# Transformer block: routed low-rank feed-forward layers around causal multi-head attention

A Trainium2 kernel in raw Bass, and a series of changes to it. Each change is traced through the code, then its result is given.

The 4096 tokens are handled in 8 chunks of 512, and each chunk passes a routed low-rank feed-forward layer, causal attention with normalised queries and keys, an output projection and a second feed-forward layer. One list, `ORDER`, fixes the sequence of steps, and every engine walks it and does its own share, with semaphores between the engines. The matmul operands of the feed-forward layers, of the projections and of the scores are split into two fp16 parts. In the turn and turnin steps an operand is transposed either by `pe.transpose` through a PSUM bank or, where `by_queue` is true, by a transposing DMA from rows kept in `area`. The buffers `area[0]` and `area[2]` hold normalised rows, split rows, `h4` and `hT` in turn.

## The inputs

The reference program's inputs, by name, type and shape:

~~~text
L0_attn_x: float32 [1, 4096, 256]
L0_attn_Wk: float32 [256, 256]
L0_attn_Wq: float32 [256, 256]
L0_attn_Wv: float32 [256, 256]
L0_attn_Wo: float32 [256, 256]
L0_attn_bo: float32 [256]
L0_attn_kln_g: float32 [16]
L0_attn_kln_b: float32 [16]
L0_attn_qln_g: float32 [16]
L0_attn_qln_b: float32 [16]
L0_ffn_base_W: float32 [256, 256]
L0_ffn_base_b: float32 [256]
L0_ffn_shared_A: float32 [16, 256]
L0_ffn_shared_B: float32 [256, 16]
L0_ffn_routed_A: float32 [6, 16, 256]
L0_ffn_routed_B: float32 [6, 256, 16]
L0_ffn_router_W: float32 [6, 256]
L0_ffn_router_b: float32 [6]
~~~

## The kernel

This version passes the check below. Parts that the changes do not touch are left out, as marked.

~~~python
import concourse.bass as bass
from concourse import mybir
from contextlib import ExitStack
import itertools
import math
F32 = mybir.dt.float32
F16 = mybir.dt.float16
BF16 = mybir.dt.bfloat16
I32 = mybir.dt.int32
ALU = mybir.AluOpType
ACTF = mybir.ActivationFunctionType
AX = mybir.AxisListType
T, D = 4096, 256
P = 128
NT = T // P
NH, HS = 16, 16
NE, R = 6, 16
NR = (NE + 1) * R
NA = NR + NE
EPS = 1e-5
CH = 512
NC = T // CH
TC = CH // P
GH = 4
NG = NH // GH
HEAD = [h // 8 * 8 + h % 4 * 2 + h % 8 // 4 for h in range(NH)]
VL = HS + 1
HR = 64
PARTS = (0, 0, 1), (0, 1, 0)
SH = 3 * HS
SHIFT = 256.0
NEG = -1e30
SAFE = 60.0
SCALE = float(D) ** -0.25
SLOTS = 3
LONG = 3
QUEUED_FRONT, QUEUED_PREPARE, QUEUED_BACK = 1, 1, NC - 1
RING = 5
XS = 4
ACC, SIDE = 6, 7
START_BANKS = (7, 5, 4, 3)
END_BANKS = (7, 0, 1, 2, 3, 4, 5)
NW = 7
BLOCKS = (0, 2, 1, 3)
FETCH = 8 * 16
FLAG_STEPS = 11
MAGIC = float(0x5F3759DF)
LOG2E = 1.4426950408889634
LN2 = 0.6931471805599453
def attention_units():
    units, batches = [], []
    for c in range(NC):
        d = TC * c
        for g in range(NG):
# ... lines 55 to 66 left out
UNITS, BATCHES = attention_units()
NU = len(UNITS)
BATCH_OF = {u: b for b, batch in enumerate(BATCHES) for u in batch[2]}
UNIT0 = [min(u for u in range(NU) if UNITS[u][0] == c) for c in range(NC)] + [NU]
GROUP_UNITS = {(c, g): [u for u in range(NU) if UNITS[u][:2] == (c, g)] for c in range(NC) for g in range(NG)}
MASKED = [sum(UNITS[v][3] is not None for v in range(u + 1)) for u in range(NU)]
GROUP_END = {b: NG * batch[0] + batch[1] for b, batch in enumerate(BATCHES) if batch[5]}
LAST_BATCH = {k: b for b, k in GROUP_END.items()}
def by_queue(stage, n):
    if stage in ("turn0", "turnin0"):
        return (n[0] if stage == "turn0" else n) >= QUEUED_FRONT
    if stage == "turn1":
        return n[0] >= QUEUED_PREPARE
    return stage in ("turn2", "turnin1") and (n[0] if stage == "turn2" else n) < QUEUED_BACK
def front(f, ln, c):
    yield 1.7, f"moments{ln}", (c, 0)
# ... lines 83 to 95 left out
    yield 1.5, f"weigh{f}", c
    yield 1.5, f"turnin{f}", c
    for a in range(2):
        yield 2.5, f"outer{f}", (c, a)
# ... lines 100 to 124 left out
def output(c):
    if c < NC - 1:
        yield 1.5, "turnout", (c, 0)
    for stage, a in (("turnout", 1), ("projout", 0), ("projout", 1)):
        yield 1.5, stage, (c, a)
def back(c):
    yield from front(1, 2, c)
    yield 0, "load", c + XS
def side_work(c):
    if c + 1 < NC:
        taken = PRELUDE.count("p") - len(list(prepare(0))) if c == 0 else 0
        yield "prep", list(itertools.chain(front(0, 0, c + 1) if c >= LONG else (), prepare(c + 1)))[taken:]
    if c + 2 <= LONG:
        taken = PRELUDE.count("f") - 2 * len(list(front(0, 0, 0))) if c == 0 else 0
        yield "ff", list(front(0, 0, c + 2))[taken:]
    if c >= 1:
        yield "out", list(output(c - 1))
    behind = [c - 2] if 2 <= c < NC - 1 else [c - 2, c - 1] if c == NC - 1 else []
    if behind:
        yield "back", list(itertools.chain(*map(back, behind)))
def startup():
    after = {("scale0", (0, 1)): [("sizes", 0)], ("turn0", (0, 1)): [("weight", 0)], ("route0", (0, 2)): [("weight", 1), ("weight", 2)],
             ("turnin0", 0): [("sizes", 1)], ("outer0", (0, 1)): [("weight", 3), ("weight", 4), ("weight", 5), ("weight", 6)]}
    for _, stage, n in front(0, 0, 0):
        yield stage, n
        yield from after.get((stage, n), [])
PRELUDE = (
    "ffwffwffwffwffwffwwfffppfppffppfppwppppfpwpppffpppfpfppfpppfppppfpppfpppfpppqpppffppppfqppqpfppfpppp"
    "pq"
)
PLACES = {
        (0, "prep"): (0, 3, 5, 9, 9, 9, 24, 27, 36, 42),
        (0, "ff"): (7, 26, 30, 32, 35, 46, 49, 53),
        (1, "prep"): (4, 4, 5, 6, 12, 18, 22, 24, 30, 30, 32, 35, 42, 42, 42, 48, 49, 53, 61, 65, 68, 74, 79, 90, 91, 95, 102, 102, 102, 112, 135,
        145),
        (1, "ff"): (13, 22, 32, 33, 36, 51, 57, 58, 59, 91, 98, 129, 139, 152),
        (1, "out"): (25, 34, 62, 80),
        (2, "prep"): (0, 12, 14, 23, 23, 29, 48, 58, 58, 60, 63, 66, 66, 68, 79, 82, 82, 111, 111, 116, 120, 120, 120, 138, 142, 151, 155, 158, 168,
        201, 231, 244),
        (2, "out"): (13, 34, 46, 48),
        (2, "back"): (56, 59, 61, 65, 75, 103, 127, 135, 137, 141, 150, 150, 190, 191, 194),
        (3, "prep"): (26, 26, 33, 42, 46, 53, 70, 79, 79, 82, 85, 90, 99, 105, 105, 132, 140, 163, 163, 175, 183, 184, 192, 192, 193, 204, 204, 204,
        210, 210, 210, 216, 222, 222, 222, 242, 251, 263, 263, 280, 280, 284, 284, 295, 321, 337),
        (3, "out"): (5, 18, 30, 35),
        (3, "back"): (42, 43, 56, 58, 82, 129, 146, 159, 197, 209, 209, 234, 244, 271, 337),
        (4, "prep"): (39, 39, 48, 54, 54, 66, 82, 120, 124, 129, 135, 139, 152, 163, 168, 181, 181, 181, 183, 188, 202, 206, 225, 225, 233, 233, 234,
        248, 250, 252, 256, 256, 268, 289, 292, 308, 316, 316, 316, 323, 325, 336, 362, 375, 423, 435),
        (4, "out"): (15, 22, 29, 40),
        (4, "back"): (60, 60, 86, 89, 101, 112, 121, 144, 222, 225, 285, 287, 299, 339, 428),
        (5, "prep"): (0, 12, 22, 22, 66, 77, 91, 96, 101, 101, 107, 114, 125, 139, 168, 168, 189, 189, 223, 235, 242, 253, 271, 275, 290, 299, 303,
        312, 326, 326, 340, 341, 346, 348, 352, 352, 355, 385, 395, 395, 395, 405, 434, 445, 462, 504),
        (5, "out"): (12, 13, 29, 46),
        (5, "back"): (50, 55, 80, 163, 167, 184, 202, 257, 273, 294, 368, 369, 410, 485, 502),
        (6, "prep"): (12, 12, 47, 56, 86, 98, 119, 120, 132, 132, 132, 143, 164, 190, 208, 240, 266, 266, 266, 278, 293, 300, 318, 323, 329, 347, 351,
        369, 369, 379, 381, 407, 411, 462, 473, 473, 474, 482, 485, 515, 515, 515, 521, 572, 609, 628),
        (6, "out"): (5, 28, 31, 62),
        (6, "back"): (75, 100, 100, 100, 132, 211, 233, 313, 320, 343, 343, 430, 452, 551, 559),
        (7, "out"): (34, 34, 38, 73),
        (7, "back"): (86, 90, 100, 102, 132, 155, 177, 183, 183, 212, 257, 257, 310, 370, 375, 403, 413, 441, 441, 441, 454, 543, 545, 549, 586, 656,
        659, 677, 714, 724),
}
def prelude():
    weights = [(0, "sizes", 0)] + [(0, "weight", k) for k in range(3)] + [(0, "sizes", 1)] + [(0, "weight", k) for k in range(3, NW)]
    chains = {"w": iter(weights), "f": itertools.chain.from_iterable(front(0, 0, c) for c in range(3)),
              "p": itertools.chain(prepare(0), prepare(1)), "q": ((0, "fetch", (0, g)) for g in range(NG))}
    for k in PRELUDE:
        _, stage, n = next(chains[k])
        yield stage, n
def schedule():
    yield from prelude()
    side = {}
    for c in range(NC):
        for name, items in side_work(c):
            for (_, stage, n), place in zip(items, PLACES[c, name], strict=True):
                side.setdefault(3 * UNIT0[c] + place, []).append((stage, n))
    yield "scores", 0
    yield "scores", 1
    values, groups, scored, split = [], [], set(), set()
    fetches = [(c, g) for c in range(1, NC) for g in range(NG)]
    def scores(u):
        yield "scores", u
        c, g = UNITS[u][:2]
        if u == GROUP_UNITS[c, g][-1]:
            scored.add((c, g))
    def fetch_ready():
        while fetches and (fetches[0][0] - 1, fetches[0][1]) in scored and (fetches[0][0], fetches[0][1] // 2) in split:
            yield "fetch", fetches.pop(0)
    def beside(place):
        for stage, n in side.get(place, []):
            yield stage, n
            if stage == "heads" and n[1] >= 2:
                split.add((n[0], n[1] - 2))
                yield from fetch_ready()
    for u in range(NU):
# ... lines 219 to 228 left out
        if groups and groups[0][0] <= u:
            k = groups.pop(0)[1]
            yield "divide", k
            if k == NG * (NC - 1) + 1:
                yield "turnout", (NC - 1, 0)
        yield from beside(3 * u + 1)
        while values and values[0][0] <= u:
# ... lines 236 to 246 left out
    for _, k in groups:
        yield "divide", k
    for _, stage, n in itertools.chain(output(NC - 1), back(NC - 1)):
        yield stage, n
ORDER = list(schedule())
def general_order(c):
    if c == 0:
        yield from startup()
    else:
        for _, stage, n in front(0, 0, c):
            yield stage, n
    for _, stage, n in prepare(c):
        yield stage, n
BANK_STAGES = ("sizes", "turn0", "turn1", "turn2", "inner0", "inner1", "turnin0", "turnin1", "outer0", "outer1", "qk", "value", "heads",
               "projout")
SPLIT_STAGES = ("turn0", "turn1", "turn2", "turnin0", "turnin1")
def on_scalar(stage, n):
    if stage == "turn0":
        return n[0] <= 3
    if stage == "turnin0":
        return n <= 3
    if stage in ("turn1", "value"):
        return n[0] <= 2
    if stage == "turn2":
        return n[0] == NC - 1
    if stage == "turnin1":
        return n == NC - 1
    return stage == "qk" and n // TC <= 2
class Step:
    def __init__(self, sem):
        self.sem, self.n = sem, 0
    def up(self):
        self.n += 1
        return self.sem, 1
    def at(self):
        return self.sem, self.n
class Pass:
    def __init__(self, name, semaphore, order, banks, scalar, x, x_in, fronts, free=None, queue=None):
        def s(q):
            return semaphore(f"{name}_{q}")
# ... lines 287 to 292 left out
        self.lg_ok, self.ex_ok = ([s(f"{q}{i}") for i in range(fronts)] for q in ("lg_ok", "ex_ok"))
        self.wt_ok = [s(f"wt_ok{i}") for i in range(fronts)]
        self.queue = queue if queue else lambda stage, n: False
        if queue:
            self.rows_ok, self.hrows_ok = [s(f"rows_ok{i}") for i in range(fronts + 1)], [s(f"hrows_ok{i}") for i in range(fronts)]
            self.turned = [[s(f"turned{i}_{a}") for a in range(2)] for i in range(fronts + 1)]
            self.hturned = [s(f"hturned{i}") for i in range(fronts)]
        self.hw_ok = [s(f"hw_ok{i}") for i in range(fronts)]
        self.sq_ok, self.ss_ok, self.norm_ok, self.high_ok, self.low_ok = (s(q) for q in ("sq_ok", "ss_ok", "norm_ok", "high_ok", "low_ok"))
        self.parts_out = [s(f"parts_out{b}") for b in range(4)]
# ... lines 303 to 306 left out
        for stage, n in order:
# ... lines 308 to 312 left out
            if parts and scalar(stage, n):
                self.high[stage, n] = (self.high_act, len(self.high) + 1)
            if stage in BANK_STAGES and not self.queue(stage, n):
                i = len(self.use)
                b = banks[i % len(banks)] if rotate else SIDE
# ... lines 318 to 321 left out
def heads(t_):
    return t_.rearrange("p (h c) -> p h c", c=HS)
def build(nc, ap, out, always_general=False):
    ctx = ExitStack()
    with ctx:
        def sb(name, shape, dt=F32):
            return ctx.enter_context(nc.sbuf_tensor(name, shape, dt))
        def semaphore(name):
            return ctx.enter_context(nc.semaphore(name))
        parts_d = nc.dram_tensor("parts_d", [2, 2, NH * HS, T], F16, kind="Internal").ap()
        shift_d = nc.dram_tensor("shift_d", [2, NH, T], F16, kind="Internal").ap()
        gains_d = nc.dram_tensor("gains_d", [4, P], F32, kind="Internal").ap()
# ... lines 334 to 340 left out
        raw_a = wraw[:, 0, 0, :]
        raw_b = wraw[:, 2, :, 0:NR + 1]
        xg = ring[:, NW * 2 * D:(NW + 2) * 2 * D].rearrange("p (n d) -> p n d", n=TC)
        GEN0 = (NW + 2) * 2 * D
# ... lines 345 to 349 left out
        xn = [q[:, 0:TC * D].rearrange("p (n d) -> p n d", n=TC) for q in area]
        h4 = [area[q][:, CH:CH + TC * (NR + 1)].rearrange("p (n c) -> p n c", n=TC) for q in (0, 2)]
        def low_half(q, i):
            return q[:, i * CH:(i + 1) * CH].bitcast(F16)
        def normed(K, ln, c, a):
            if ln != 1 and K.queue(f"turn{ln}", (c, a)):
                a = 0
            return xn[ln][:, 2 * a:2 * a + 2, :]
        def parts_rows(ln, a):
            return low_half(area[ln], 2 + a if ln == 1 else 1)
        def hrows(f):
            return low_half(area[2 * f], 0)
        def hT(K, f, c):
            return low_half(area[2 * f], 1 if K.queue(f"turnin{f}", c) else 0).rearrange("p (n s t) -> p n s t", n=TC, s=2)
        qn = area[1][:, :].rearrange("p (n c) -> p n c", n=TC)
        xnT = [sb(f"xnT{i}", [P, TC, 2, 2, P], F16) for i in range(3)]
# ... lines 366 to 382 left out
        aT = sb("aT", [P, 2, 2, NA], F16)
        bT = sb("bT", [NR + 1, 2, D], F16)
        qkT = sb("qkT", [P, 2, 2, 2 * D], F16)
        vT = sb("vT", [P, 2, 2, D], F16)
# ... lines 387 to 418 left out
        ps = ctx.enter_context(nc.psum_tensor("ps", [P, 8 * CH], F32))
        def bank(b, n=1):
            return ps[:, b * CH:(b + n) * CH]
        x_in = [semaphore(f"x_in{c}") for c in range(NC)]
        out_done = [semaphore(f"out_done{c}") for c in range(NC)]
        W_IN = [semaphore(f"w_in{k}") for k in range(NW)]
        W_NEED = [48, 16, 16 * 5, 16, 16, 16, 16]
        gains_in, rows_in, vec_in, gains_out = (semaphore(q) for q in ("gains_in", "rows_in", "vec_in", "gains_out"))
        sums_zero, sums_ok = semaphore("sums_zero"), semaphore("sums_ok")
        ones_in, shift_in = semaphore("ones_in"), semaphore("shift_in")
        const, zeroed, bnd = (semaphore(q) for q in ("const", "zeroed", "bnd"))
        gen_in, gen_mm, gen_max, gen_tr, gen_copy, gen_out = (semaphore(q) for q in (
            "gen_in", "gen_mm", "gen_max", "gen_tr", "gen_copy", "gen_out"))
        s_ok, exp_ok, mask_ok, pv, acc_read, bo_ok, att_ok = (semaphore(q) for q in (
            "s_ok", "exp_ok", "mask_ok", "pv", "acc_read", "bo_ok", "att_ok"))
        def att_parts(c):
            return xnT[1 if c == NC - 1 else 2]
        def x_main(c):
            return x_all[:, c % XS, :, :]
        main = Pass("m", semaphore, ORDER, START_BANKS, on_scalar, x_main, lambda c: (x_in[c], 16), 2, (exp_ok, NU), by_queue)
        gen = Pass("g", semaphore, [q for c in range(NC) for q in general_order(c)], (SIDE,), lambda *_: False, lambda c: xg,
                   lambda c: (gen_in, 16 * (c + 1)), 1)
        out_v = out[0].rearrange("(n p) d -> p n d", p=P)
        x_v = ap["x"][0].rearrange("(n p) d -> p n d", p=P)
        NCONST = 21
        gen_parts = {}
        GEN = {n: [(h, k, j0) for h in range(NH) for k, j0 in enumerate(range(0, (n + 1) * P, 4 * CH))] for n in range(NT)}
        GEN_AT = [sum(len(GEN[m]) for m in range(n)) for n in range(NT + 1)]
        block = ctx.enter_context(nc.Block())
        def weigh(e, K, f, c):
            e.wait_ge(*K.done[f"inner{f}", c])
            if K.queue(f"turnin{f}", c):
                e.memset(hrows(f).rearrange("p (m c) -> p m c", c=P)[:, :, NR + 1:P], 0.0).then_inc(K.hw_ok[f], 1)
            e.wait_ge(K.wt_ok[f], c + 1)
            e.tensor_copy(h4[f][:, :, NR:NR + 1], power[0][:, 6:7].unsqueeze(1).broadcast_to([P, TC, 1])).then_inc(K.hw_ok[f], 1)
            e.tensor_tensor(h4[f][:, :, 0:NR].rearrange("p n (e r) -> p n e r", r=R), h4[f][:, :, 0:NR].rearrange("p n (e r) -> p n e r", r=R),
                            wt[f][:, :, :].unsqueeze(3).broadcast_to([P, TC, NE + 1, R]), ALU.mult).then_inc(K.hw_ok[f], 1)
        def weighed(K, f, c):
            return sum(3 if K.queue(f"turnin{f}", m) else 2 for m in range(c + 1))
        def square(e, K, n):
            if n >= 1:
                e.wait_ge(K.ss_ok, n)
            if n >= TC and n % TC == 0:
                e.wait_ge(K.high_ok, n)
                e.wait_ge(K.low_ok, n)
            e.wait_ge(*K.done["qk", n])
            e.tensor_tensor(sq[:, :], qn[:, n % TC, :], qn[:, n % TC, :], ALU.mult).then_inc(K.sq_ok, 1)
        def low(e, K, c, b):
            k = TC * c + BLOCKS.index(b)
            e.wait_ge(K.high_ok, k + 1)
            e.tensor_tensor(split[:, 1, b, :], qT[k % 2][:, :], split[:, 0, b, :], ALU.subtract).then_inc(K.low_ok, 1)
        def weight_blocks(k):
            if k == 0:
                return [(raw_a[0:NA, ib * P:(ib + 1) * P], NA, P, ib * NA) for ib in range(2)]
            if k == 2:
                return [(raw_b[:, ob, :], P, NR + 1, ob * P) for ob in range(2)]
            return [(wraw[:, k, ob, ib * P:(ib + 1) * P], P, P, ib * D + ob * P) for ib in range(2) for ob in range(2)]
        def weight_target(k, part):
            b = bank(k % 3)
            if k == 0:
                return aT[:, part, :, :], b[:, 0:2 * NA].rearrange("p (a c) -> p a c", a=2)
            if k == 2:
                return bT[0:NR + 1, part, :], b[0:NR + 1, 0:D]
            dst = {1: baseT[:, part, :, :], 3: qkT[:, part, :, 0:D], 4: qkT[:, part, :, D:2 * D], 5: vT[:, part, :, :], 6: woT[:, part, :, :]}[k]
            return dst, b.rearrange("p (a c) -> p a c", a=2)
        def moved(K, stage, n, part=0):
            if stage in ("turn0", "turn1", "turn2"):
                c, a = n
                i = int(stage[-1])
                if K.queue(stage, n):
                    rows = parts_rows(i, a).rearrange("p (n s d) -> p n s d", n=2, s=2)
                    return rows[:, :, part, :], normed(K, i, c, a)
                return (xnT[i][:, 2 * a:2 * a + 2, part, :, :].rearrange("p n b t -> p b n t"),
                        bank(K.bank[stage, n]).rearrange("p (b n t) -> p b n t", b=2, n=2))
            if stage in ("turnin0", "turnin1"):
                f = int(stage[-1])
                if K.queue(stage, n):
                    return hrows(f).rearrange("p (n s c) -> p n s c", n=TC, s=2)[:, :, part, 0:NR + 1], h4[f]
                return hT(K, f, n)[0:NR + 1, :, part, :], bank(K.bank[stage, n])[0:NR + 1, :].rearrange("p (n t) -> p n t", n=TC)
            b = K.bank[stage, n]
            if stage == "qk":
                return qn[:, n % TC, :], bank(b)
            c, a = n
            n0 = c * TC + 2 * a
            return vf[:, n0:n0 + 2, :, 0:HS], bank(b).rearrange("p (n h c) -> p n h c", n=2, c=HS)
        def wait_rows(e, stage, n):
            if stage in ("turnin0", "turnin1"):
                e.wait_ge(main.hw_ok[int(stage[-1])], weighed(main, int(stage[-1]), n))
            else:
                c, a = n
                e.wait_ge(main.xn_ok[int(stage[-1])], 2 * c + a + 1)
                if a == 1 and stage != "turn1":
                    e.wait_ge(main.turned[int(stage[-1])][0], 16 * turns_before(stage, c + 1))
        def turns_before(stage, c):
            return sum(by_queue(stage, m if stage in ("turnin0", "turnin1") else (m, 0)) for m in range(c))
        @block.sync
        def _(sp):
            def load_x(c):
                sp.dma_start(x_main(c), x_v[:, c * TC:(c + 1) * TC, :]).then_inc(x_in[c], 16)
            def write_parts(K, c, b):
                k, t = TC * c + BLOCKS.index(b), slice(c * CH, (c + 1) * CH)
                sp.wait_ge(K.low_ok, k + 1)
                sp.dma_start(parts_d[:, b // 2, b % 2 * P:(b % 2 + 1) * P, t].rearrange("s p t -> p s t"), split[:, :, b, :]).then_inc(K.parts_out[b], 16)
                if b >= 2:
                    sp.wait_ge(K.parts_out[b], 16 * (c + 1))
                    rows = parts_d[:, 1, b % 2 * P:(b % 2 + 1) * P, t].rearrange("s (p e d) t -> s e d p t", p=4, e=2)
                    for e in range(2):
                        for i, s in enumerate(PARTS[1]):
                            sp.dma_start(keys[HR * e + HS * i:HR * e + HS * (i + 1), b % 2 * 4:b % 2 * 4 + 4, t], rows[s, e]).then_inc(K.k_in[c % len(K.k_in)][b % 2], 16)
            def turn_rows(K, ln, c, a):
# ... lines 529 to 536 left out
                if ln == 2:
                    sp.wait_ge(*K.done["projout", (min(c + 1, NC - 2), 1)])
                sp.dma_start_transpose(xnT[ln][:, 2 * a:2 * a + 2, :, :, :].rearrange("p n s b t -> p (n s b) t"), parts_rows(ln, a)).then_inc(K.turned[ln][a], 16)
            def turn_hrows(K, f, c):
                sp.wait_ge(K.hrows_ok[f], turns_before(f"turnin{f}", c) + 1)
                sp.dma_start_transpose(hT(K, f, c).rearrange("p n s t -> p (n s) t"), hrows(f)).then_inc(K.hturned[f], 16)
            def fetch(K, c, g):
                t = slice(c * CH, (c + 1) * CH)
                if K is main and c >= 1:
                    sp.wait_ge(s_ok, GROUP_UNITS[c - 1, g][-1] + 1)
                sp.wait_ge(K.parts_out[g // 2], 16 * (c + 1))
                rows = parts_d[:, 0, g * GH * HS:(g + 1) * GH * HS, t].rearrange("s (p e d) t -> s e d p t", p=2, e=2)
                shifts = shift_d[:, g * GH:(g + 1) * GH, t].rearrange("s (p e) t -> e s p t", e=2)
                for e in range(2):
                    for i, s in enumerate(PARTS[0]):
                        sp.dma_start(queries[HR * e + HS * i:HR * e + HS * (i + 1), 2 * g:2 * g + 2, :], rows[s, e]).then_inc(K.q_in[g], 16)
                    sp.dma_start(queries[HR * e + SH:HR * e + SH + 2, 2 * g:2 * g + 2, :], shifts[e]).then_inc(K.q_in[g], 16)
# ... lines 554 to 557 left out
            sp.dma_start(raw_a[0:R, :], ap["shared_A"]).then_inc(W_IN[0], 16)
            sp.dma_start(raw_a[R:NR, :], ap["routed_A"].rearrange("e r d -> (e r) d")).then_inc(W_IN[0], 16)
            sp.dma_start(raw_a[NR:NA, :], ap["router_W"]).then_inc(W_IN[0], 16)
            sp.dma_start(wraw[:, 1, :, :], half(ap["base_W"])).then_inc(W_IN[1], 16)
            sp.dma_start(rb[:, :], ap["router_b"].partition_broadcast(P)).then_inc(vec_in, 16)
# ... lines 563 to 570 left out
            for e in range(2):
                sp.dma_start(keys[HR * e + SH:HR * e + SH + 2, :, :].rearrange("r p (k t) -> r (p k) t", t=CH),
                             ones.unsqueeze(1).broadcast_to([2, NH // 2 * NC, CH])).then_inc(ones_in, 16)
            for i in range(2):
                sp.dma_start(shift_d.rearrange("r h t -> (r h) t")[:, i * T // 2:(i + 1) * T // 2], zeros).then_inc(shift_in, 16)
# ... lines 576 to 582 left out
            with sp.If(value == 0):
                sp.wait_ge(shift_in, 32)
                sp.wait_ge(ones_in, 32)
                for c in range(NC):
                    if c >= 1:
                        sp.wait_ge(gen_max, GEN_AT[TC * c])
# ... lines 589 to 602 left out
            for stage, n in ORDER:
# ... lines 604 to 608 left out
                elif stage in ("turn0", "turn1", "turn2") and by_queue(stage, n):
                    turn_rows(main, int(stage[-1]), *n)
                elif stage in ("turnin0", "turnin1") and by_queue(stage, n):
                    turn_hrows(main, int(stage[-1]), n)
                elif stage == "heads":
                    write_parts(main, *n)
                elif stage == "fetch":
                    fetch(main, *n)
                elif stage == "load" and n < NC:
                    sp.wait_ge(out_done[n - XS], 32)
                    load_x(n)
            for c in range(NC):
                sp.wait_ge(out_done[c], 32)
        @block.gpsimd
        def _(pool):
            def select(o, k, pattern, cm, op, fill):
                pool.memset(o, 0.0).then_inc(const, 1)
                pool.wait_ge(const, 2 * k + 1)
                pool.affine_select(out=o, in_=o, compare_op=op, fill=fill, base=0, pattern=pattern,
                                   channel_multiplier=cm).then_inc(const, 1)
# ... lines 629 to 652 left out
            for stage, n in ORDER:
# ... lines 654 to 657 left out
                elif stage in ("moments0", "moments1", "moments2") and n[1] == 1:
                    ln = int(stage[-1])
                    pool.wait_ge(main.var_ok[ln], n[0] + 1)
                    pool.tensor_tensor(rstd[ln][:, :], var[ln][:, 0, :], minus_half[:, :].broadcast_to([P, TC]), ALU.pow).then_inc(main.rstd_ok[ln], 1)
# ... lines 662 to 677 left out
        def _(act):
# ... lines 679 to 685 left out
            for b in range(2):
                act.dma_start(raw_b[:, b, NR:NR + 1], ap["base_b"][b * P:(b + 1) * P].rearrange("(a n) -> a n", n=1)).then_inc(W_IN[2], 16)
            act.wait_ge(sums_zero, 1)
            act.activation(den[0:1, 0:1], sums[0:1, 3:4], ACTF.Exp, bias=0.0, scale=1.0)
            def squares(weights):
                for k in weights:
                    raw = raw_a[0:NA, :] if k == 0 else raw_b if k == 2 else wraw[:, k, :, :]
                    rows = NA if k == 0 else P
                    col = k if k < 3 else k + 1
                    scrap = sq[0:rows, 0:D] if k == 0 else sq[:, 0:2 * (NR + 1)].rearrange("p (a c) -> p a c", a=2) if k == 2 else sq[:, :].rearrange("p (a c) -> p a c", a=2)
                    if k >= 1:
                        act.wait_ge(sums_ok, k)
                    act.wait_ge(W_IN[k], W_NEED[k])
                    act.activation(scrap, raw, ACTF.Square, bias=0.0, scale=1.0, accum_out=sums[0:rows, col:col + 1]).then_inc(sums_ok, 1)
# ... lines 700 to 726 left out
        def _(dve):
            def rsqrt_seed(own, y, v, z):
                dve.wait_ge(*own.at())
                dve.tensor_scalar(z.bitcast(I32), v.bitcast(I32), 1, None, ALU.logical_shift_right).then_inc(*own.up())
                dve.wait_ge(*own.at())
                dve.tensor_scalar(y.bitcast(I32), z.bitcast(I32), -1.0, MAGIC, ALU.mult, ALU.add).then_inc(*own.up())
            def rsqrt_steps(own, y, v, z, count):
                for _ in range(count):
                    dve.wait_ge(*own.at())
                    dve.scalar_tensor_tensor(out=z, in0=y, scalar=-0.5, in1=y, op0=ALU.mult, op1=ALU.mult).then_inc(*own.up())
                    dve.wait_ge(*own.at())
                    dve.tensor_tensor(z, z, v, ALU.mult).then_inc(*own.up())
                    dve.wait_ge(*own.at())
                    dve.scalar_tensor_tensor(out=y, in0=z, scalar=1.5, in1=y, op0=ALU.add, op1=ALU.mult).then_inc(*own.up())
# ... lines 741 to 763 left out
            def scale(K, ln, c, a):
                x = K.x(c)
                dve.wait_ge(*K.own.at())
                if K is main:
                    dve.wait_ge(K.rstd_ok[ln], c + 1)
                if a == 1 and ln != 1 and K.queue(f"turn{ln}", (c, a)):
                    dve.wait_ge(K.rows_ok[ln], 2 * turns_before(f"turn{ln}", c) + 1)
                for i in range(2):
                    n = 2 * a + i
                    m = dve.tensor_scalar(normed(K, ln, c, a)[:, i, :], x[:, n, :], mv[ln][:, n, 0:1], rstd[ln][:, n:n + 1], ALU.subtract, ALU.mult)
                m.then_inc(K.xn_ok[ln], 1)
            def move(K, stage, n):
                dst, src = moved(K, stage, n)
                if stage == "value":
                    dve.wait_ge(const, NCONST)
                dve.wait_ge(K.ready, K.use[stage, n])
                dve.tensor_copy(dst, src).then_inc(K.read, 1)
            def move_parts(K, stage, n):
                high, src = moved(K, stage, n)
                low = moved(K, stage, n, 1)[0]
                queued, i = K.queue(stage, n), int(stage[-1])
                if K.scalar(stage, n):
                    dve.wait_ge(*K.high[stage, n])
# ... lines 787 to 839 left out
            def weight_low(K, k):
                high, src = weight_target(k, 0)
                dve.wait_ge(K.w_high, k + 1)
                dve.tensor_tensor(weight_target(k, 1)[0], src, high, ALU.subtract).then_inc(K.w_ok, 1)
            def inner(K, f, c):
                key = (f"inner{f}", c)
                tiles = bank(K.bank[key])[:, 0:TC * NA].rearrange("p (n c) -> p n c", n=TC)
                dve.wait_ge(vec_in, 32)
                dve.wait_ge(K.ready, K.use[key])
                dve.scalar_tensor_tensor(out=lg[f][:, :, :], in0=tiles[:, :, NR:NA], scalar=power[0][:, 4:5],
                                         in1=rb[:, :].unsqueeze(1).broadcast_to([P, TC, NE]), op0=ALU.mult, op1=ALU.add).then_inc(*K.own.up())
                dve.tensor_scalar(h4[f][:, :, 0:NR], tiles[:, :, 0:NR], power[0][:, 3:4], None, ALU.mult).then_inc(K.read, 1)
            def exponential(own, f):
                l, e_, ip_, fp_, fr_ = lg[f][:, :, :], ex[f][:, :, :], ip[f][:, :, :], fp[f][:, :, :], fr[f][:, :, :]
# ... lines 854 to 872 left out
            def route(K, f, c, k):
# ... lines 874 to 893 left out
                    dve.tensor_reduce(rank_.unsqueeze(3), gt_, AX.X, ALU.add).then_inc(*own.up())
                else:
                    if K is main:
                        dve.wait_ge(K.ex_ok[f], c + 1)
                    else:
                        exponential(own, f)
                    dve.tensor_reduce(r[:, 1, :].unsqueeze(2), e_, AX.X, ALU.add).then_inc(*own.up())
                    dve.scalar_tensor_tensor(out=rank_, in0=rank_, scalar=2.0, in1=e_, op0=ALU.is_lt, op1=ALU.mult).then_inc(*own.up())
                    dve.wait_ge(*own.at())
                    dve.tensor_reduce(r[:, 2, :].unsqueeze(2), rank_, AX.X, ALU.add).then_inc(*own.up())
                    dve.wait_ge(*own.at())
                    dve.scalar_tensor_tensor(out=r[:, 3, :], in0=r[:, 1, :], scalar=1e-6, in1=r[:, 2, :], op0=ALU.mult, op1=ALU.add).then_inc(*own.up())
                    dve.wait_ge(*own.at())
                    dve.reciprocal(r[:, 3, :], r[:, 3, :]).then_inc(*own.up())
                    if c >= 1:
                        dve.wait_ge(K.hw_ok[f], weighed(K, f, c - 1))
                    dve.wait_ge(*own.at())
                    dve.tensor_tensor(wt[f][:, :, 1:NE + 1], rank_, per_tile(3), ALU.mult).then_inc(K.wt_ok[f], 1)
            def outer(K, f, c, a):
                key, x = (f"outer{f}", (c, a)), K.x(c)[:, 2 * a:2 * a + 2, :]
                dve.wait_ge(K.ready, K.use[key])
                dve.scalar_tensor_tensor(out=x, in0=bank(K.bank[key]).rearrange("p (n d) -> p n d", n=2), scalar=power[0][:, 5:6], in1=x,
                                         op0=ALU.mult, op1=ALU.add).then_inc(K.read, 1)
            def sum_squares(K, n):
                dve.wait_ge(K.sq_ok, n + 1)
                dve.tensor_reduce(ss[:, n % TC, :].unsqueeze(2), heads(sq[:, :]), AX.X, ALU.add).then_inc(K.ss_ok, 1)
            def roots(K, c, k):
                v, y, z = (t_[:, :, :].rearrange("p n h -> p (n h)") for t_ in (ss, inv, tmp))
                if k == 0:
                    dve.wait_ge(K.ss_ok, TC * (c + 1))
                    for i in range(2):
                        part = ss[:, :, i * NH:(i + 1) * NH]
                        dve.tensor_scalar(part, part, 1.0 / HS, epsq[:, i:i + 1], ALU.mult, ALU.add).then_inc(*K.own.up())
                    rsqrt_seed(K.own, y, v, z)
                else:
                    rsqrt_steps(K.own, y, v, z, k)
            def norm(K, n):
                q = heads(qn[:, n % TC, :])
                dve.wait_ge(K.sq_ok, n + 1)
                dve.wait_ge(*K.own.at())
                dve.tensor_tensor(q, q, inv[:, n % TC, :].unsqueeze(2).broadcast_to([P, 2 * NH, HS]), ALU.mult).then_inc(K.norm_ok, 1)
# ... lines 935 to 948 left out
            def front_and_heads(K, stage, n):
# ... lines 950 to 955 left out
                elif stage in ("moments0", "moments1", "moments2"):
                    moments(K, int(stage[-1]), *n)
                elif stage in ("scale0", "scale1", "scale2"):
                    scale(K, int(stage[-1]), *n)
                elif stage in SPLIT_STAGES:
                    move_parts(K, stage, n)
# ... lines 962 to 964 left out
                elif stage in ("inner0", "inner1"):
                    inner(K, int(stage[-1]), n)
                elif stage in ("route0", "route1"):
                    route(K, int(stage[-1]), *n)
                elif stage in ("outer0", "outer1"):
                    outer(K, int(stage[-1]), *n)
                elif stage == "squares":
                    sum_squares(K, n)
# ... lines 973 to 1031 left out
            with dve.If(value == 0):
                for c in range(NC):
                    for stage, n in general_order(c):
                        if stage == "weight":
# ... lines 1036 to 1071 left out
            for stage, n in ORDER:
# ... lines 1073 to 1089 left out
                elif stage == "turnout":
                    c, i = n
                    back_ = (sq, qT[1])[i][:, :] if c == NC - 1 else area[2][:, i * CH:(i + 1) * CH]
                    parts = att_parts(c)
                    dve.wait_ge(*main.own.at())
# ... lines 1095 to 1108 left out
        def _(pe):
            def mm(o, lhsT, rhs, start, stop):
                return pe.matmul(o, lhsT, rhs, start=start, stop=stop, skip_group_check=True)
            def side_bank(K, key):
                if K.last[key]:
                    pe.wait_ge(*K.last[key])
                return bank(K.bank[key])
            def mm_parts(o, lhsT, rhs, start, stop):
                mm(o, lhsT(0), rhs(0), start, False)
                mm(o, lhsT(0), rhs(1), False, False)
                return mm(o, lhsT(1), rhs(0), False, stop)
            def sizes(K, s):
                key = ("sizes", s)
                b = side_bank(K, key)
                pe.wait_ge(const, NCONST)
                pe.wait_ge(sums_ok, 3 if s == 0 else NW)
                mm(b[:, 0:4], ones_sq, sums[:, 4 * s:4 * s + 4], True, True).then_inc(K.ready, 1)
# ... lines 1126 to 1137 left out
            def wait_turned(K, ln, c):
                for a in range(2):
                    if K.queue(f"turn{ln}", (c, a)):
                        pe.wait_ge(K.turned[ln][a], 16 * turns_before(f"turn{ln}", c + 1))
                    else:
                        pe.wait_ge(*K.done[f"turn{ln}", (c, a)])
            def turn(K, ln, c, a):
                key = (f"turn{ln}", (c, a))
                if K.queue(*key):
                    return
                b = side_bank(K, key)
                pe.wait_ge(const, NCONST)
                pe.wait_ge(K.xn_ok[ln], 2 * c + a + 1)
                for ib in range(2):
                    for i in range(2):
                        m = pe.transpose(b[:, ib * D + i * P:ib * D + (i + 1) * P], normed(K, ln, c, a)[:, i, ib * P:(ib + 1) * P], ident[:, :])
                m.then_inc(K.ready, 1)
            def inner(K, f, c):
                key = (f"inner{f}", c)
                b = side_bank(K, key)
                pe.wait_ge(K.w_ok, 1)
                wait_turned(K, 2 * f, c)
                for i in range(TC):
                    for ib in range(2):
                        m = mm_parts(b[:, i * NA:(i + 1) * NA], lambda s: xnT[2 * f][:, i, s, ib, :], lambda s: aT[:, s, ib, :],
                                     i == 0 and ib == 0, i == TC - 1 and ib == 1)
                m.then_inc(K.ready, 1)
            def turn_inner(K, f, c):
                key = (f"turnin{f}", c)
                if K.queue(*key):
                    return
                b = side_bank(K, key)
                pe.wait_ge(K.hw_ok[f], weighed(K, f, c))
                for i in range(TC):
                    m = pe.transpose(b[0:NR + 1, i * P:(i + 1) * P], h4[f][:, i, :], ident[:, :])
                m.then_inc(K.ready, 1)
            def outer(K, f, c, a, parts=(0, 1)):
                key = (f"outer{f}", (c, a))
                b = side_bank(K, key) if 0 in parts else bank(K.bank[key])
                pe.wait_ge(K.w_ok, 3)
                if 1 in parts:
                    if K.queue(f"turnin{f}", c):
                        pe.wait_ge(K.hturned[f], 16 * turns_before(f"turnin{f}", c + 1))
                    else:
                        pe.wait_ge(*K.done[f"turnin{f}", c])
                for i in range(2):
                    t = 2 * a + i
                    o = b[:, i * D:(i + 1) * D]
                    for ib in range(2):
                        if 0 in parts:
                            mm_parts(o, lambda s: xnT[2 * f][:, t, s, ib, :], lambda s: baseT[:, s, ib, :], i == 0 and ib == 0, False)
                    if 1 in parts:
                        m = mm_parts(o, lambda s: hT(K, f, c)[0:NR + 1, t, s, :], lambda s: bT[:, s, :], False, i == 1)
                if 1 in parts:
                    m.then_inc(K.ready, 1)
            def project(K, n):
                c = n // TC
                b = side_bank(K, ("qk", n))
                pe.wait_ge(K.w_ok, 5)
                wait_turned(K, 1, c)
                for ib in range(2):
                    m = mm_parts(b, lambda s: xnT[1][:, n % TC, s, ib, :], lambda s: qkT[:, s, ib, :], ib == 0, ib == 1)
                m.then_inc(K.ready, 1)
            def value(K, c, a):
                b = side_bank(K, ("value", (c, a)))
                pe.wait_ge(K.w_ok, 6)
                wait_turned(K, 1, c)
                for i in range(2):
                    for ib in range(2):
                        m = mm_parts(b[:, i * D:(i + 1) * D], lambda s: xnT[1][:, 2 * a + i, s, ib, :],
                                     lambda s: vT[:, s, ib, :], i == 0 and ib == 0, i == 1 and ib == 1)
                m.then_inc(K.ready, 1)
            def turn_heads(K, c, b):
                o = side_bank(K, ("heads", (c, b)))
                pe.wait_ge(K.norm_ok, TC * (c + 1))
                for i in range(TC):
                    m = pe.transpose(o[:, i * P:(i + 1) * P], qn[:, i, b * P:(b + 1) * P], ident[:, :])
                m.then_inc(K.ready, 1)
# ... lines 1216 to 1238 left out
            with pe.If(flag_value == 0):
                for c in range(NC):
                    for stage, n in general_order(c):
                        front_and_heads(gen, stage, n)
# ... lines 1243 to 1331 left out
INPUTS = {
# ... lines 1333 to 1337 left out
def kernel(**inputs):
# ... lines 1339 to 1343 left out
    for name, short in INPUTS.items():
        a = np.ascontiguousarray(inputs[name])
        arrays[f"in_{short}"] = a
        aps[short] = nc.dram_tensor(f"in_{short}", a.shape, mybir.dt.from_np(a.dtype), kind="ExternalInput").ap()
    shape = tuple(inputs["L0_attn_x"].shape)
    out = nc.dram_tensor("out_x", shape, F32, kind="ExternalOutput").ap()
# ... lines 1350 to 1353 left out
~~~

## The check

Each version is built for the chip and then run in the instruction-level simulator with its race detector on. The run must end, and the outputs must be finite and agree with the reference within bounds. A version can fail by a data race (a PSUM bank conflict among them), a semaphore race, a deadlock, NaN or inf, wrong values, a read of memory that it has not written, or a refusal by the build. The simulator fills memory that was never written with NaN and refuses most reads of bytes that still belong to an earlier tile.

## Change 1, to the kernel above

~~~diff
--- before.py
+++ after.py
@@ -446,15 +446,11 @@
         GEN_AT = [sum(len(GEN[m]) for m in range(n)) for n in range(NT + 1)]
         block = ctx.enter_context(nc.Block())
         def weigh(e, K, f, c):
+            e.wait_ge(K.wt_ok[f], c + 1)
             e.wait_ge(*K.done[f"inner{f}", c])
-            if K.queue(f"turnin{f}", c):
-                e.memset(hrows(f).rearrange("p (m c) -> p m c", c=P)[:, :, NR + 1:P], 0.0).then_inc(K.hw_ok[f], 1)
-            e.wait_ge(K.wt_ok[f], c + 1)
             e.tensor_copy(h4[f][:, :, NR:NR + 1], power[0][:, 6:7].unsqueeze(1).broadcast_to([P, TC, 1])).then_inc(K.hw_ok[f], 1)
             e.tensor_tensor(h4[f][:, :, 0:NR].rearrange("p n (e r) -> p n e r", r=R), h4[f][:, :, 0:NR].rearrange("p n (e r) -> p n e r", r=R),
                             wt[f][:, :, :].unsqueeze(3).broadcast_to([P, TC, NE + 1, R]), ALU.mult).then_inc(K.hw_ok[f], 1)
-        def weighed(K, f, c):
-            return sum(3 if K.queue(f"turnin{f}", m) else 2 for m in range(c + 1))
         def square(e, K, n):
             if n >= 1:
                 e.wait_ge(K.ss_ok, n)
@@ -503,7 +499,7 @@
             return vf[:, n0:n0 + 2, :, 0:HS], bank(b).rearrange("p (n h c) -> p n h c", n=2, c=HS)
         def wait_rows(e, stage, n):
             if stage in ("turnin0", "turnin1"):
-                e.wait_ge(main.hw_ok[int(stage[-1])], weighed(main, int(stage[-1]), n))
+                e.wait_ge(main.hw_ok[int(stage[-1])], 2 * (n + 1))
             else:
                 c, a = n
                 e.wait_ge(main.xn_ok[int(stage[-1])], 2 * c + a + 1)
@@ -906,7 +902,7 @@
                     dve.wait_ge(*own.at())
                     dve.reciprocal(r[:, 3, :], r[:, 3, :]).then_inc(*own.up())
                     if c >= 1:
-                        dve.wait_ge(K.hw_ok[f], weighed(K, f, c - 1))
+                        dve.wait_ge(K.hw_ok[f], 2 * c)
                     dve.wait_ge(*own.at())
                     dve.tensor_tensor(wt[f][:, :, 1:NE + 1], rank_, per_tile(3), ALU.mult).then_inc(K.wt_ok[f], 1)
             def outer(K, f, c, a):
@@ -1167,7 +1163,7 @@
                 if K.queue(*key):
                     return
                 b = side_bank(K, key)
-                pe.wait_ge(K.hw_ok[f], weighed(K, f, c))
+                pe.wait_ge(K.hw_ok[f], 2 * (c + 1))
                 for i in range(TC):
                     m = pe.transpose(b[0:NR + 1, i * P:(i + 1) * P], h4[f][:, i, :], ident[:, :])
                 m.then_inc(K.ready, 1)
~~~

The change drops the memset that zeroed columns NR + 1 to P of hrows(f), swaps the two waits in weigh, and replaces weighed with a fixed two increments of hw_ok per chunk. Two things are to be checked: whether every byte of hrows(f) that turn_hrows transposes has been written, with the padding reaching no matmul, and whether every wait on hw_ok matches weigh's remaining increments.

`NR + 1` is 113. `hrows(f)` is 512 fp32 columns of area[2 * f] read as 8 blocks of 128 fp16. `moved` gives the split only columns `0:NR + 1` of each block, so 15 columns per block keep older bytes, and `turn_hrows` hands all of `hrows(f)` to `dma_start_transpose`. The first chunk by DMA is chunk 1 of f = 0. There `normed` sets `a = 0`, so both `scale` steps had put fp32 values into columns 0 to 511 of area[0]. Columns 114 to 127 are seven whole fp32 words, each with one half of low mantissa bits: 7 * 8 * 128 = 7168 halves. Read as fp16, one bit pattern in 32 has an all-ones exponent, so the transpose reads NaN.

`outer` takes only `hT(K, f, c)[0:NR + 1, t, s, :]`, so the padding reaches no matmul and no output depends on it; it is the check's rule on NaN that is broken.

The counts do hold: `weigh` raises hw_ok twice per chunk, matching `2 * c`, `2 * (c + 1)` and `2 * (n + 1)`, and both swapped waits still precede its first write.

Verdict: it produces NaN or inf.

Result: the version produced NaN or inf.

~~~text
NonfiniteError: area0 has 241 nan elements, 0.183868408203125%
~~~

## Change 2, to the kernel above

~~~diff
--- before.py
+++ after.py
@@ -906,7 +906,7 @@
                     dve.wait_ge(*own.at())
                     dve.reciprocal(r[:, 3, :], r[:, 3, :]).then_inc(*own.up())
                     if c >= 1:
-                        dve.wait_ge(K.hw_ok[f], weighed(K, f, c - 1))
+                        dve.wait_ge(K.hw_ok[f], 2 * c)
                     dve.wait_ge(*own.at())
                     dve.tensor_tensor(wt[f][:, :, 1:NE + 1], rank_, per_tile(3), ALU.mult).then_inc(K.wt_ok[f], 1)
             def outer(K, f, c, a):
~~~

The change makes route wait for hw_ok[f] at 2 * c, in place of weighed(K, f, c - 1), before it writes wt[f]. Two things are to be checked: whether weigh's multiply for chunk c - 1 has finished reading wt[f] when hw_ok[f] reaches 2 * c, and whether the turnin and outer steps of chunk c - 1 order that multiply before route's write.

For f = 0, `weigh` raises hw_ok twice in chunk 0 and three times in every later chunk, so the multiply of chunk c - 1 is increment 3c - 1. `2 * c` equals that only at c = 1. At c = 3 the wait passes at 6, the memset of chunk 2, while the multiply is increment 8. For f = 1 the multiply is 3c against 2c. The wait alone therefore no longer covers the read of wt[f].

The later steps of chunk c - 1 do. `wait_rows` holds the split of h4[f] for the full `weighed` count, and in chunk 0 of f = 0 `turn_inner` holds PE to it. `turn_hrows` transposes the split rows, and PE's `outer` waits for 16 per transpose on `K.hturned[f]`; the Trainium skill's DMA page says the full 16 means all data landed. PE then raises `K.ready`, for which DVE's `outer` waits with `dve.wait_ge(K.ready, K.use[key])`. `front` ends with the outer steps, and chunks follow in turn, so DVE passes that wait before `route` of chunk c writes wt[f]. The lower threshold cannot block.

Verdict: it passes the check.

Result: the version passed the check.

## Change 3, to the kernel above

~~~diff
--- before.py
+++ after.py
@@ -34,7 +34,7 @@
 SCALE = float(D) ** -0.25
 SLOTS = 3
 LONG = 3
-QUEUED_FRONT, QUEUED_PREPARE, QUEUED_BACK = 1, 1, NC - 1
+QUEUED_FRONT, QUEUED_PREPARE, QUEUED_BACK = 3, 2, NC - 1
 RING = 5
 XS = 4
 ACC, SIDE = 6, 7
~~~

The change raises QUEUED_FRONT to 3 and QUEUED_PREPARE to 2, so more early chunks are transposed by pe.transpose through PSUM. Two things are to be checked: whether each bank that the added turn0, turnin0 and turn1 steps take is drained before its next user writes it, and whether xn, h4 and hT, which share area[0], never overlap while live in those chunks.

`by_queue` is now false for turn0 and turnin0 of chunks 1 and 2 and for turn1 of chunk 1: 4 + 2 + 2 = 8 added steps. `Pass` assigns a bank under `not self.queue(stage, n)`, and `turn` and `turn_inner` return on the same test, so each added entry of `use` has one `m.then_inc(K.ready, 1)`. Each step opens with `side_bank`, which waits for `K.last[key]`. Consumers wait as well: `inner`, `project` and `value` call `wait_turned`, and `outer` waits for `K.done[f"turnin{f}", c]`. PE passes a consumer only with those banks drained. The DMA counts follow `by_queue` too, since `turns_before` and `weighed` sum over it.

In area[0], xn takes fp32 columns 0 to 1023, h4 takes 512 to 963, and this form of hT takes 0 to 511. DVE's `inner` writes h4 after PE's inner, which follows both transposes of xn; the Trainium skill's TensorE page has matmuls complete in program order. hT is filled from the bank that `turn_inner` writes later, and misses h4's columns. DVE's `outer` waits until PE has read hT, and `scale` of the next chunk follows it on DVE.

Verdict: it passes the check.

Result: the version passed the check.

## Change 4, to the kernel above

This one passes the check and is taken as given; later changes start from it.

~~~diff
--- before.py
+++ after.py
@@ -153,35 +153,35 @@
     "pq"
 )
 PLACES = {
-        (0, "prep"): (0, 3, 5, 9, 9, 9, 24, 27, 36, 42),
-        (0, "ff"): (7, 26, 30, 32, 35, 46, 49, 53),
-        (1, "prep"): (4, 4, 5, 6, 12, 18, 22, 24, 30, 30, 32, 35, 42, 42, 42, 48, 49, 53, 61, 65, 68, 74, 79, 90, 91, 95, 102, 102, 102, 112, 135,
-        145),
-        (1, "ff"): (13, 22, 32, 33, 36, 51, 57, 58, 59, 91, 98, 129, 139, 152),
-        (1, "out"): (25, 34, 62, 80),
-        (2, "prep"): (0, 12, 14, 23, 23, 29, 48, 58, 58, 60, 63, 66, 66, 68, 79, 82, 82, 111, 111, 116, 120, 120, 120, 138, 142, 151, 155, 158, 168,
-        201, 231, 244),
-        (2, "out"): (13, 34, 46, 48),
-        (2, "back"): (56, 59, 61, 65, 75, 103, 127, 135, 137, 141, 150, 150, 190, 191, 194),
-        (3, "prep"): (26, 26, 33, 42, 46, 53, 70, 79, 79, 82, 85, 90, 99, 105, 105, 132, 140, 163, 163, 175, 183, 184, 192, 192, 193, 204, 204, 204,
-        210, 210, 210, 216, 222, 222, 222, 242, 251, 263, 263, 280, 280, 284, 284, 295, 321, 337),
-        (3, "out"): (5, 18, 30, 35),
-        (3, "back"): (42, 43, 56, 58, 82, 129, 146, 159, 197, 209, 209, 234, 244, 271, 337),
-        (4, "prep"): (39, 39, 48, 54, 54, 66, 82, 120, 124, 129, 135, 139, 152, 163, 168, 181, 181, 181, 183, 188, 202, 206, 225, 225, 233, 233, 234,
-        248, 250, 252, 256, 256, 268, 289, 292, 308, 316, 316, 316, 323, 325, 336, 362, 375, 423, 435),
-        (4, "out"): (15, 22, 29, 40),
-        (4, "back"): (60, 60, 86, 89, 101, 112, 121, 144, 222, 225, 285, 287, 299, 339, 428),
-        (5, "prep"): (0, 12, 22, 22, 66, 77, 91, 96, 101, 101, 107, 114, 125, 139, 168, 168, 189, 189, 223, 235, 242, 253, 271, 275, 290, 299, 303,
-        312, 326, 326, 340, 341, 346, 348, 352, 352, 355, 385, 395, 395, 395, 405, 434, 445, 462, 504),
-        (5, "out"): (12, 13, 29, 46),
-        (5, "back"): (50, 55, 80, 163, 167, 184, 202, 257, 273, 294, 368, 369, 410, 485, 502),
-        (6, "prep"): (12, 12, 47, 56, 86, 98, 119, 120, 132, 132, 132, 143, 164, 190, 208, 240, 266, 266, 266, 278, 293, 300, 318, 323, 329, 347, 351,
-        369, 369, 379, 381, 407, 411, 462, 473, 473, 474, 482, 485, 515, 515, 515, 521, 572, 609, 628),
-        (6, "out"): (5, 28, 31, 62),
-        (6, "back"): (75, 100, 100, 100, 132, 211, 233, 313, 320, 343, 343, 430, 452, 551, 559),
-        (7, "out"): (34, 34, 38, 73),
-        (7, "back"): (86, 90, 100, 102, 132, 155, 177, 183, 183, 212, 257, 257, 310, 370, 375, 403, 413, 441, 441, 441, 454, 543, 545, 549, 586, 656,
-        659, 677, 714, 724),
+        (0, "prep"): (1, 3, 3, 7, 8, 8, 21, 24, 36, 45),
+        (0, "ff"): (7, 8, 28, 30, 30, 40, 47, 54),
+        (1, "prep"): (10, 18, 22, 26, 28, 29, 30, 46, 48, 51, 52, 55, 55, 56, 57, 57, 57, 58, 61, 61, 61, 61, 61, 63, 63, 79, 79, 87, 100,
+        107, 118, 135),
+        (1, "ff"): (0, 28, 32, 44, 50, 52, 68, 69, 85, 94, 95, 106, 126, 155),
+        (1, "out"): (3, 19, 33, 84),
+        (2, "prep"): (11, 21, 23, 27, 27, 38, 41, 53, 61, 72, 77, 82, 87, 87, 99, 115, 116, 124, 131, 131, 131, 140, 142, 145, 148, 148,
+        148, 163, 165, 173, 186, 213),
+        (2, "out"): (5, 21, 30, 42),
+        (2, "back"): (45, 49, 51, 51, 51, 70, 100, 100, 117, 117, 131, 131, 197, 234, 239),
+        (3, "prep"): (3, 22, 22, 22, 26, 50, 74, 74, 83, 83, 100, 118, 125, 133, 137, 141, 145, 150, 154, 158, 162, 180, 194, 198, 200,
+        204, 208, 208, 208, 210, 214, 219, 223, 233, 237, 241, 246, 247, 248, 248, 248, 259, 279, 295, 311, 327),
+        (3, "out"): (0, 0, 5, 50),
+        (3, "back"): (52, 66, 80, 111, 117, 130, 156, 157, 172, 221, 225, 244, 267, 315, 323),
+        (4, "prep"): (11, 21, 22, 24, 32, 57, 67, 77, 87, 87, 87, 87, 136, 161, 162, 163, 170, 174, 178, 181, 205, 213, 220, 227, 232, 244,
+        259, 267, 270, 289, 289, 311, 313, 318, 322, 329, 332, 337, 341, 345, 348, 352, 353, 376, 396, 416),
+        (4, "out"): (1, 1, 4, 31),
+        (4, "back"): (50, 61, 74, 76, 85, 85, 117, 117, 130, 132, 135, 135, 184, 275, 349),
+        (5, "prep"): (0, 20, 21, 22, 22, 22, 55, 59, 68, 79, 94, 99, 99, 116, 116, 116, 116, 133, 145, 150, 166, 186, 214, 214, 228, 239,
+        252, 252, 252, 276, 301, 307, 308, 329, 338, 361, 361, 361, 385, 397, 414, 432, 461, 478, 484, 500),
+        (5, "out"): (0, 0, 5, 33),
+        (5, "back"): (39, 47, 74, 75, 98, 111, 141, 162, 192, 195, 228, 333, 333, 409, 510),
+        (6, "prep"): (13, 26, 38, 39, 39, 39, 91, 97, 99, 101, 106, 109, 141, 163, 184, 187, 198, 219, 221, 224, 234, 251, 262, 275, 288,
+        301, 306, 307, 337, 355, 355, 360, 385, 398, 408, 408, 408, 422, 434, 436, 456, 507, 507, 542, 570, 616),
+        (6, "out"): (0, 0, 38, 63),
+        (6, "back"): (76, 82, 86, 88, 90, 166, 191, 228, 270, 279, 295, 412, 445, 482, 494),
+        (7, "out"): (14, 20, 56, 85),
+        (7, "back"): (88, 94, 100, 105, 111, 134, 157, 176, 176, 227, 252, 264, 276, 304, 305, 306, 306, 306, 306, 373, 379, 428, 459, 459,
+        459, 459, 459, 658, 700, 731),
 }
 def prelude():
     weights = [(0, "sizes", 0)] + [(0, "weight", k) for k in range(3)] + [(0, "sizes", 1)] + [(0, "weight", k) for k in range(3, NW)]
~~~

## Change 5, on top of change 4

~~~diff
--- before.py
+++ after.py
@@ -34,7 +34,7 @@
 SCALE = float(D) ** -0.25
 SLOTS = 3
 LONG = 3
-QUEUED_FRONT, QUEUED_PREPARE, QUEUED_BACK = 1, 1, NC - 1
+QUEUED_FRONT, QUEUED_PREPARE, QUEUED_BACK = 3, 2, NC - 1
 RING = 5
 XS = 4
 ACC, SIDE = 6, 7
~~~

The change raises QUEUED_FRONT to 3 and QUEUED_PREPARE to 2 under the new PLACES, giving more early transposes to the tensor engine. Two things are to be checked: whether the added bank uses in ORDER leave every wait of PE, ACT and DVE satisfiable, and whether turned, hturned and rows_ok order xnT and area correctly at the first chunk that goes by DMA.

Eight steps gain a bank: four turn0 and two turnin0 in chunks 1 and 2, and two turn1 in chunk 1. `Pass` extends `use` under `not self.queue(stage, n)`, and PE's `turn` and `turn_inner` raise `ready` once each under the same test, so increments match thresholds. `on_scalar` reads no QUEUED constant. `weighed` gives 2, 4, 6, then 9 at chunk 3, as `weigh` raises hw_ok. Every engine walks the one `ORDER`, and `side_bank` waits on a bank's earlier user, so the added steps close no circle.

turn0 first goes by DMA in chunk 3, with `turns_before` 0. Both halves use xn columns 0 to 511, and `scale` for a = 1 waits for rows_ok[0] at 1. They also share one `parts_rows` slot, and `wait_rows` waits for turned[0][0] at 16. PE waits for 16 on each turned and on hturned[0], the full count of one DMA. xnT[0] was last read by outer0 (2, 1), for which DVE waits before `scale` of chunk 3 raises xn_ok. For turn1, chunk 2 is first: its slots `2 + a` are separate, and PE waits for 16 on each. Chunk 2 went by DMA before this change too, after the same `project` and `value` steps of chunk 1.

Verdict: it passes the check.

Result: the version passed the check.
